# A change to a kernel

A Trainium2 kernel in Tile for eight cores. Each change is traced through the code before it is run; then its result is given, and at the end why.

## The inputs

From the reference program:

~~~python
kernel_name = 'mk_adaln_d1_jaxref_r8_506a92'
~~~

The reference program's inputs, by name, type and shape, before any split over the cores:

~~~text
L0_attn_x: bfloat16 [4, 512, 128]
L0_attn_wq: bfloat16 [128, 1024]
L0_attn_wk: bfloat16 [128, 256]
L0_attn_wv: bfloat16 [128, 256]
L0_attn_wr: bfloat16 [128, 64]
L0_attn_wo: bfloat16 [1024, 128]
L0_ffn_w_router: bfloat16 [128, 8]
L0_ffn_w_up: bfloat16 [7, 128, 512]
L0_ffn_w_gate: bfloat16 [7, 128, 512]
L0_ffn_w_down: bfloat16 [7, 512, 128]
L0_ffn_ws_up: bfloat16 [128, 512]
L0_ffn_ws_gate: bfloat16 [128, 512]
L0_ffn_ws_down: bfloat16 [512, 128]
L0_c: bfloat16 [4, 128]
L0_wmod: bfloat16 [128, 768]
~~~

## The kernel

This version passes the check below. Parts that the changes do not touch are left out, as marked.

~~~python
import math
from contextlib import ExitStack
import numpy as np
import concourse.bass as bass
from concourse import mybir
from concourse.kernels import custom_comms
DT = mybir.dt
F32, F16, BF16, F32R = DT.float32, DT.float16, DT.bfloat16, DT.float32r
ACT = mybir.ActivationFunctionType
ALU = mybir.AluOpType
AX = mybir.AxisListType
MAGIC = 12582912.0
TWO_PI = 6.283185
BIGM = 16384.0
def input_shard_spec():
    return {
        "L0_attn_x": (("core_a", "core_b"), None, None),
        "L0_attn_wq": (None, "hbm"),
        "L0_attn_wk": (None, "hbm"),
        "L0_attn_wv": (None, "hbm"),
        "L0_attn_wr": (None, "hbm"),
        "L0_attn_wo": ("hbm", None),
        "L0_c": (("core_a", "core_b"), None),
    }
def kernel(tc, ins, outs):
# ... lines 26 to 37 left out
    c32[:, 133] = MAGIC
    c16 = np.zeros((128, 384), np.float16)
    c16[:, 0:128] = np.eye(128)
    c16[:, 128:256] = np.triu(np.ones((128, 128)), 1)
    c16[:, 256:384] = 1.0
    csel = np.zeros((16, 8, 128), np.float32)
    for hl in range(2):
        for t in range(4):
            for s in range(2):
                csel[8 * hl + 4 * s + t, 4 * hl + t, 64 * s : 64 * s + 64] = 1.0
    csel_d = nc.inline_tensor(csel.reshape(16, 1024), name="cseltab")
    c32_d = nc.inline_tensor(c32, name="c32tab")
    c16_d = nc.inline_tensor(c16, name="c16tab")
    with ExitStack() as es:
        cst = es.enter_context(tc.sbuf_pool(name="cst", bufs=1))
        dram = es.enter_context(tc.tile_pool(name="dram", bufs=1, space=bass.MemoryType.DRAM))
        psW = es.enter_context(tc.psum_pool(name="psW", bufs=1))
        at = es.enter_context(ExitStack())
        psS = at.enter_context(tc.psum_pool(name="psS", bufs=3))
        psR = at.enter_context(tc.psum_pool(name="psR", bufs=2))
        psO = at.enter_context(tc.psum_pool(name="psO", bufs=2))
        pid = nc.sync.partition_id()
        g = pid % 2
        vid = nc.vector.partition_id()
        gv = vid % 2
        def ps(pool, tag, shape=(128, 512), dt=F32):
            return pool.tile(list(shape), dt, name=tag, tag=tag)
        xb = cst.tile([128, 4, 128], BF16, name="xb")
        nc.sync.dma_start(out=xb[:], in_=x_in[0].rearrange("(t p) e -> p t e", p=128))
        cc = cst.tile([128, 1], BF16, name="cc")
        nc.scalar.dma_start(out=cc[:], in_=ins["L0_c"][:, :].rearrange("o e -> e o"))
        wmod = cst.tile([128, 768], BF16, name="wmod")
        nc.scalar.dma_start(out=wmod[:], in_=ins["L0_wmod"][:, :])
        k32 = cst.tile([128, 136], F32, name="k32")
        nc.sync.dma_start(out=k32[:], in_=c32_d[:, 0:136])
        wrs = cst.tile([128, 32], BF16, name="wrs")
        nc.sync.dma_start(out=wrs[:], in_=ins["L0_attn_wr"][:, :])
        k16 = cst.tile([128, 384], F16, name="k16")
        nc.sync.dma_start(out=k16[:], in_=c16_d[:, :])
        wqs = cst.tile([128, 512], BF16, name="wqs")
        nc.sync.dma_start(out=wqs[:], in_=ins["L0_attn_wq"][:, :])
        wks = cst.tile([128, 128], BF16, name="wks")
        nc.sync.dma_start(out=wks[:], in_=ins["L0_attn_wk"][:, :])
        wvs = cst.tile([128, 128], BF16, name="wvs")
        nc.sync.dma_start(out=wvs[:], in_=ins["L0_attn_wv"][:, :])
        wos = cst.tile([128, 8, 128], BF16, name="wos")
# ... lines 84 to 86 left out
        xh = cst.tile([128, 2, 128], BF16, name="xh")
        nc.sync.dma_start(
            out=xh[:],
            in_=x_in[0, bass.ds(g * 256, 256), :].rearrange("(t p) e -> p t e", p=128),
        )
        wu = cst.tile([128, 8, 512], BF16, name="wu")
        wg = cst.tile([128, 8, 512], BF16, name="wg")
        wd = cst.tile([128, 8, 4, 128], BF16, name="wd")
        wrt = cst.tile([128, 8], BF16, name="wrt")
        id32 = k32[:, 0:128]
# ... lines 97 to 105 left out
        modc = cst.tile([128, 6], F32, name="modc")
        opc = cst.tile([128, 6], F32, name="opc")
        gab = cst.tile([128, 2, 128], F32, name="gab")
        mrow = cst.tile([128, 2, 128], F32, name="mrow")
        recv = cst.tile([128, 8, 256], F32, name="recv")
        def layernorm(wk1, src, nt, tag):
            st = wk1.tile([128, nt, 6], F32, name=tag + "st")
            mv = wk1.tile([128, nt, 2], F32, name=tag + "mv")
            sd = wk1.tile([128, nt], F32, name=tag + "sd")
            rs = wk1.tile([128, nt], F32, name=tag + "rs")
            nm = wk1.tile([128, nt], F32, name=tag + "nm")
            xn = wk1.tile([128, nt, 128], F32, name=tag + "xn")
# ... lines 118 to 132 left out
        def transpose_mod(wk1, pt, xn, nt, ica, isa, tag, wkh=None):
# ... lines 134 to 136 left out
            h32 = wk1.tile([128, n], F32, name=tag + "h32")
            hh = (wkh or wk1).tile([128, n], F16, name=tag + "hh")
            hl = (wkh or wk1).tile([128, n], F16, name=tag + "hl")
# ... lines 140 to 148 left out
        if True:
# ... lines 150 to 155 left out
            for i in range(2):
                qkt_ = wkA.tile([128, 2, 4, 512], F32R, name=f"qkt{i}")
                nc.gpsimd.memset(qkt_[64:128].bitcast(F32), 0.0)
                qktt.append(qkt_)
            ec = wk1.tile([128, 1], F32, name="ec")
# ... lines 161 to 163 left out
            rc = wk1.tile([128, 1], F32, name="rc")
            nc.vector.reciprocal(out=rc[:], in_=ec[:])
            sc = wk1.tile([128, 1], F32, name="sc")
            nc.vector.tensor_tensor(out=sc[:], in0=rc[:], in1=cc[:], op=ALU.mult)
            sc2 = wkA.tile([128, 2], F16, name="sc2")
            nc.vector.tensor_copy(out=sc2[:, 0:1], in_=sc[:])
            nc.vector.tensor_tensor(out=sc2[:, 1:2], in0=sc[:], in1=sc2[:, 0:1], op=ALU.subtract)
            pm = ps(psR, "pr")
            for j in range(6):
                nc.tensor.matmul(
                    out=pm[:, 2 * j : 2 * j + 2], lhsT=wmod[:, j * 128 : (j + 1) * 128], rhs=sc2[:],
                    start=True, stop=True,
                )
            mod2 = wk1.tile([128, 6, 2], F32, name="mod2")
# ... lines 178 to 180 left out
            _, hh, hl = transpose_mod(wk1, ps(psO, "po"), xn, 4, 1, 0, "a", wkA)
            pl = ps(psR, "pr")
# ... lines 183 to 188 left out
            lg = wk1.tile([128, 4, 8, 4], F32, name="lg")
            nc.vector.tensor_copy(out=lg[:].rearrange("p t h n -> p (t h n)"), in_=pl[:, 0:128])
            m1 = wk1.tile([128, 4, 8], F32, name="m1")
            m2 = wk1.tile([128, 4, 8], F32, name="m2")
            qmt = wk1.tile([128, 4, 8, 2, 5], F16, name="qmt")
# ... lines 194 to 199 left out
            lg2 = wk1.tile([128, 4, 8, 4], F32, name="lg2")
# ... lines 201 to 208 left out
            mem = wk1.tile([128, 4, 8, 4], F16, name="mem")
            nc.vector.tensor_tensor(out=mem[:], in0=qmt[:, :, :, 0, 0:4], in1=qmt[:, :, :, 1, 0:4], op=ALU.add)
            pc = ps(psR, "pr")
# ... lines 212 to 217 left out
            ppt = wk1.tile([128, 4, 8, 2], F16, name="ppt")
            sm = wk1.tile([128, 32, 2, 4], F32, name="sm")
# ... lines 220 to 228 left out
            wkd = wk1.tile([128, 2, 2, 4, 32], BF16, name="wkd")
# ... lines 230 to 233 left out
            wqd = wkA.tile([128, 4, 2, 2, 2, 32], BF16, name="wqd")
            def dup_wq(p):
                for lh in range(2):
                    nc.gpsimd.tensor_copy(
                        out=wqd[:, p, lh],
                        in_=wqs[:].rearrange("p (h l f) -> p h l f", l=2, f=32)[:, 2 * p : 2 * p + 2, lh, :]
                        .unsqueeze(2).to_broadcast([128, 2, 2, 32]),
                    )
            dup_wq(0)
            ppb = wk1.tile([128, 4, 4, 4, 32], F16, name="ppb")
            def spread_pos(p, eng):
                src = ppt[:].rearrange("p t h s -> p t (h s)")[:, :, 4 * p : 4 * p + 4]
                eng(out=ppb[:, p], in_=src.unsqueeze(3).to_broadcast([128, 4, 4, 32]))
            spread_pos(0, nc.vector.tensor_copy)
            for p in range(1, 4):
                spread_pos(p, nc.gpsimd.tensor_copy)
            for p in range(1, 4):
                dup_wq(p)
            pmk = ps(psR, "pr")
            for t in range(4):
                nc.tensor.matmul(
                    out=pmk[0:80, t * 128 : (t + 1) * 128],
                    lhsT=qmt[:, t].rearrange("p h s c -> p (h s c)"), rhs=id16, start=True, stop=True,
                )
            qkm = wk1.tile([80, 2, 512], F32, name="qkm")
# ... lines 259 to 262 left out
            mk_d = dram.tile([80, 2, 512], F32, name="mk_d")
            nc.sync.dma_start(out=mk_d[:], in_=qkm[:])
            kk = wkA.tile([128, 2, 2, 512], F32, name="kk")
            def project_k(kv):
                for lh in range(2):
                    pk = ps(psO, "po")
                    for i, hx in enumerate((hh, hl)):
                        nc.tensor.matmul(
                            out=pk[:], lhsT=wkd[:, kv, lh].rearrange("p r f -> p (r f)"), rhs=hx[:],
                            start=(i == 0), stop=(i == 1),
                        )
                    nc.scalar.copy(out=kk[:, kv, lh, :], in_=pk[:])
            project_k(0)
            cs = wkA.tile([128, 4, 2, 512], F32, name="cs")
            def angles(p):
                pa = ps(psS, "sc")
                for t in range(4):
                    nc.tensor.matmul(
                        out=pa[:, t * 128 : (t + 1) * 128],
                        lhsT=ppb[:, p, t].rearrange("p a f -> p (a f)"), rhs=id16, start=True, stop=True,
                    )
                a1 = wk1.tile([128, 512], F32, name="a1", bufs=2)
                if p == 0:
                    nc.vector.tensor_scalar(
                        out=a1[:], in0=pa[:], scalar1=theta, scalar2=MAGIC, op0=ALU.mult, op1=ALU.add
                    )
                    nc.vector.tensor_scalar(out=a1[:], in0=a1[:], scalar1=MAGIC, scalar2=None, op0=ALU.subtract)
                else:
                    nc.scalar.activation(out=a1[:], in_=pa[:], func=ACT.Identity, scale=theta, bias=magc)
                    nc.gpsimd.tensor_scalar(out=a1[:], in0=a1[:], scalar1=MAGIC, scalar2=None, op0=ALU.subtract)
                w, aw = cs[:, p, 1, :], cs[:, p, 0, :]
                nc.vector.scalar_tensor_tensor(
                    out=w, in0=pa[:], scalar=theta, in1=a1[:], op0=ALU.mult, op1=ALU.subtract
                )
                nc.scalar.activation(out=aw, in_=w, func=ACT.Abs)
                nc.scalar.activation(out=w, in_=w, func=ACT.Sin, scale=TWO_PI)
                nc.scalar.activation(out=aw, in_=aw, func=ACT.Sin, scale=-TWO_PI, bias=halfpi)
            angles(0)
            def rope_proj(p):
                pq = [ps(psR, "pr") for _ in range(2)]
                for lh in range(2):
                    for i, hx in enumerate((hh, hl)):
                        nc.tensor.matmul(
                            out=pq[lh][:], lhsT=wqd[:, p, lh].rearrange("p a b f -> p (a b f)"), rhs=hx[:],
                            start=(i == 0), stop=(i == 1),
                        )
                return pq
            def rope(p, pq):
                kv = p // 2
                C, S = cs[:, p, 0, :], cs[:, p, 1, :]
                stg = rq.tile([128, 2, 2, 512], F32R, name="stg", bufs=1)
                klo, khi = kk[:, kv, 0, :], kk[:, kv, 1, :]
                tk = [rq.tile([128, 512], F32, name=f"tk{i}", bufs=1) for i in range(2)]
                tq = [rq.tile([128, 512], F32, name=f"tq{i}", bufs=1) for i in range(2)]
                nc.gpsimd.tensor_tensor(out=tk[0][:], in0=khi, in1=C, op=ALU.mult)
                nc.gpsimd.tensor_tensor(out=tk[1][:], in0=klo, in1=S, op=ALU.mult)
                nc.gpsimd.tensor_tensor(out=stg[:, 1, 1, :], in0=tk[0][:], in1=tk[1][:], op=ALU.add)
                for dst, a_, b_, c_, d_, op_ in (
                    (stg[:, 0, 0, :], pq[0][:], C, pq[1][:], S, ALU.subtract),
                    (stg[:, 0, 1, :], pq[1][:], C, pq[0][:], S, ALU.add),
                    (stg[:, 1, 0, :], klo, C, khi, S, ALU.subtract),
                ):
                    nc.vector.tensor_tensor(out=tq[0][:], in0=a_, in1=b_, op=ALU.mult)
                    nc.vector.tensor_tensor(out=tq[1][:], in0=c_, in1=d_, op=ALU.mult)
                    nc.vector.tensor_tensor(out=dst, in0=tq[0][:], in1=tq[1][:], op=op_)
                qkt = qktt[p % 2]
                for r in range(4):
                    for lh in range(2):
                        nc.sync.dma_start(
                            out=qkt[32 * lh : 32 * lh + 32, :, r, :].bitcast(F32),
                            in_=stg[32 * r : 32 * r + 32, :, lh, :].bitcast(F32),
                        )
                    if r == 0:
                        nc.sync.dma_start(
                            out=qkt[64:69].bitcast(F32),
                            in_=mk_d[20 * p : 20 * p + 20].rearrange("(r c) a n -> c a r n", c=5),
                        )
            rope(0, rope_proj(0))
# ... lines 341 to 343 left out
            vv = [wkA.tile([128, 4, 2, 128], F32R, name=f"vv{s}") for s in range(2)]
            vone = wk1.tile([128, 8, 64], F32, name="vone")
            nc.gpsimd.memset(vone[:], 0.0)
            nc.gpsimd.memset(vone[:, :, 0:1], 1.0)
            for s in range(2):
                nc.gpsimd.tensor_copy(
                    out=vv[s][:].rearrange("p t k c -> p (t k) c")[:, :, 64 - 64 * s : 128 - 64 * s], in_=vone[:]
                )
            pv = ps(psR, "pr")
            for t in range(4):
                for i, hx in enumerate((hh, hl)):
                    nc.tensor.matmul(
                        out=pv[:, t * 128 : (t + 1) * 128], lhsT=hx[:, t * 128 : (t + 1) * 128], rhs=wvs[:],
                        start=(i == 0), stop=(i == 1),
                    )
# ... lines 359 to 363 left out
            wdif = wkA.tile([128, 4, 8], F32, name="wdif")
            nc.vector.tensor_tensor(out=wdif[:], in0=m2[:], in1=m1[:], op=ALU.subtract)
            late = wkA.tile([128, 1], F32, name="late")
            nc.vector.tensor_scalar(out=late[:], in0=cs[:, 3, 0, 0:1], scalar1=0.0, scalar2=None, op0=ALU.mult)
            pre.close()
            rp = at.enter_context(tc.sbuf_pool(name="rp", bufs=2))
            wor = wkA.tile([128, 8, 128], F32R, name="wor")
            ww = wkA.tile([128, 8, 2, 4], F32, name="ww")
            wsum = wkA.tile([128, 4, 8], F32, name="wsum")
            selr = wkA.tile([16, 8, 128], F32R, name="selr")
            nc.sync.dma_start(out=selr[:].rearrange("p a b -> p (a b)").bitcast(F32), in_=csel_d[:, :])
            QB = [0, 512, 1024, 1536, 2048]
            CHUNKS = (((0, 0),), ((0, 1), (0, 3)), ((1, 0),), ((1, 1), (1, 3)), ((0, 2), (1, 2)))
            base = {}
            for ci, ch in enumerate(CHUNKS):
                o = QB[ci]
                for t_, jb in ch:
                    base[t_, jb] = o
                    o += 512 - 128 * jb
            PVORDER = [(0, 0), (0, 1), (0, 3), (1, 0), (1, 1), (1, 3), (0, 2), (1, 2)]
            pw = ps(psW, "pw")
            Ps, Ys = {}, {}
            BATCH = ((0, 2), (2, 4), (4, 6), (6, 7), (7, 8))
            bof = {h: bi for bi, (h0, h1) in enumerate(BATCH) for h in range(h0, h1)}
            den = [rp.tile([8 * (h1 - h0), 128], F32, name=f"den{bi}", bufs=1) for bi, (h0, h1) in enumerate(BATCH)]
            wrow = [wkA.tile([8 * (h1 - h0), 128], F32, name=f"wr{bi}") for bi, (h0, h1) in enumerate(BATCH)]
            coef = [
                rp.tile([8 * (h1 - h0), 128], F32R, name=f"coef{bi}", bufs=1) for bi, (h0, h1) in enumerate(BATCH)
            ]
            def view(P, o0, step, cnt):
                v = P[:].rearrange("p (a b) -> p a b", b=128)
                i0, k = o0 // 128, step // 128
                return v[:, i0 : i0 + k * (cnt - 1) + 1 : k, :]
            def mask_diag(P, o0, step, cnt):
                blk = view(P, o0, step, cnt)
                nc.gpsimd.affine_select(
                    out=blk, in_=blk, compare_op=ALU.is_ge, fill=0.0, base=0,
                    pattern=[[0, cnt], [1, 128]], channel_multiplier=-1,
                )
            def qk(u, ci):
                p, r = divmod(u, 4)
                s = r % 2
                if ci == 0:
                    Ps[u] = rp.tile([128, 2560], F32R, name="P", bufs=3)
                P = Ps[u]
                qt = qktt[p % 2]
                sp = ps(psS, "sc")
                o = 0
                for t_, jb in CHUNKS[ci]:
                    n = 512 - 128 * jb
                    nc.tensor.matmul(
                        out=sp[:, o : o + n], lhsT=qt[:, 1, r - s + t_, jb * 128 : jb * 128 + 128],
                        rhs=qt[:, 0, r, jb * 128 : 512], start=True, stop=True,
                    )
                    o += n
                nc.scalar.activation(out=P[:, QB[ci] : QB[ci] + 512], in_=sp[:], func=ACT.Exp, scale=0.125)
                if ci == 3:
                    mask_diag(P, 0, 512, 4)
                    mask_diag(P, 896, 1024, 2)
                elif ci == 4:
                    mask_diag(P, 2048, 256, 2)
            pos_ = {}
            def pvm(u, lo, hi):
                p, r = divmod(u, 4)
                s, kv = r % 2, p // 2
                if lo == 0:
                    pos_[u] = ps(psO, "po")
                po, P = pos_[u], Ps[u]
                for i in range(lo, hi):
                    v, jb = PVORDER[i]
                    n = 512 - 128 * jb
                    c0 = base[v, jb]
                    nc.tensor.matmul(
                        out=po[:, jb * 128 : 512], lhsT=vv[s][:, jb, kv, :], rhs=P[:, c0 : c0 + n],
                        start=(i == 0), stop=(i == 7),
                    )
            def evac(u):
                p, r = divmod(u, 4)
                h, s = 2 * p + r // 2, r % 2
                po = pos_.pop(u)
                Ps.pop(u)
                Y = rp.tile([128, 512], F32, name=f"Y{s}", bufs=4)
                Ys[h, s] = Y
                bi = bof[h]
                row = 8 * (h - BATCH[bi][0]) + 4 * s
                if s == 0:
                    nc.scalar.copy(out=Y[0:65], in_=po[0:65])
                else:
                    nc.vector.tensor_copy(out=Y[:], in_=po[:])
                nc.gpsimd.dma_start(
                    out=den[bi][row : row + 4, :],
                    in_=Y[64 - 64 * s : 65 - 64 * s, :].rearrange("o (t c) -> o t c", t=4),
                )
            def batch_coef(bi):
                nc.vector.reciprocal(out=den[bi][:], in_=den[bi][:])
                nc.vector.tensor_tensor(out=coef[bi][:], in0=den[bi][:], in1=wrow[bi][:], op=ALU.mult)
            def post(h):
                bi = bof[h]
                nr = 8 * (BATCH[bi][1] - BATCH[bi][0])
                cb = ps(psR, "pr")
                for t in range(4):
                    nc.tensor.matmul(
                        out=cb[:, t * 128 : (t + 1) * 128], lhsT=selr[0:nr, 4 * (h - BATCH[bi][0]) + t, :],
                        rhs=coef[bi][:], start=True, stop=True,
                    )
                yT = rp.tile([128, 512], F32R, name="yT")
                for s in range(2):
                    sl = slice(64 * s, 64 * s + 64)
                    nc.vector.tensor_tensor(out=yT[sl], in0=Ys[h, s][sl], in1=cb[sl], op=ALU.mult)
                return yT
            def wo_mm(h, yT):
                for t in range(4):
                    nc.tensor.matmul(
                        out=pw[:, t * 128 : (t + 1) * 128], lhsT=yT[:, t * 128 : (t + 1) * 128],
                        rhs=wor[:, h, :], start=(h == 0 and t == 0), stop=(h == 7), skip_group_check=True,
                    )
            nc.gpsimd.tensor_copy(out=wor[:], in_=wos[:])
            nc.scalar.activation(out=wdif[:], in_=wdif[:], func=ACT.Exp, bias=late[:])
            nc.vector.tensor_scalar(out=wsum[:], in0=wdif[:], scalar1=1.0, scalar2=None, op0=ALU.add)
            nc.vector.reciprocal(out=ww[:, :, 0, :], in_=wsum[:].rearrange("p t h -> p h t"))
            nc.vector.tensor_tensor(
                out=ww[:, :, 1, :], in0=wdif[:].rearrange("p t h -> p h t"), in1=ww[:, :, 0, :], op=ALU.mult
            )
            pend = []
            with tc.manual_schedule(
                engines={mybir.EngineType.PE, mybir.EngineType.Activation, mybir.EngineType.SP}
            ):
                for u in range(17):
                    if u % 4 == 0 and u < 12:
                        rope(u // 4 + 1, rope_proj(u // 4 + 1))
                    if u == 1:
                        pwr = ps(psR, "pr")
                        for bi, (h0, h1) in enumerate(BATCH):
                            nc.tensor.matmul(
                                out=pwr[0 : 8 * (h1 - h0), 0:128],
                                lhsT=ww[:, h0:h1].rearrange("p h s t -> p (h s t)"), rhs=id32,
                                start=True, stop=True,
                            )
                            nc.vector.tensor_copy(out=wrow[bi][:], in_=pwr[0 : 8 * (h1 - h0), 0:128])
                            if bi < 4:
                                pwr = ps(psR, "pr")
                    for ci in range(5):
                        if u < 16:
                            qk(u, ci)
                        if u > 0 and ci > 0:
                            pvm(u - 1, 2 * (ci - 1), 2 * ci)
                    if u > 0:
                        evac(u - 1)
                    for bi, (h0, h1) in enumerate(BATCH):
                        if u == 2 * h1 + 2 and u < 16:
                            batch_coef(bi)
                        for h in range(h0, h1):
                            if u == 2 * h1 + 2 + (h - h0) and u < 16:
                                pend.append((h, post(h)))
                    if len(pend) > 1 or (pend and u == 15):
                        h, y = pend.pop(0)
                        wo_mm(h, y)
                    if u == 16:
                        for bi in (2, 3, 4):
                            h0, h1 = BATCH[bi]
                            if 2 * h1 + 2 >= 16:
                                batch_coef(bi)
                            for h in range(h0, h1):
                                if 2 * h1 + 2 + (h - h0) >= 16:
                                    pend.append((h, post(h)))
                                if len(pend) > 1:
                                    wo_mm(*pend.pop(0))
                        while pend:
                            wo_mm(*pend.pop(0))
                    if u == 3:
                        nc.sync.dma_start(out=wrt[:], in_=ins["L0_ffn_w_router"][:, :])
                        nc.sync.dma_start(out=wg[:, 7, :], in_=ins["L0_ffn_ws_gate"][:, :])
                        nc.sync.dma_start(out=wu[:, 7, :], in_=ins["L0_ffn_ws_up"][:, :])
                    if u in (5, 6, 7):
                        e0, e1 = ((0, 2), (2, 5), (5, 7))[u - 5]
                        nc.sync.dma_start(
                            out=wg[:, e0:e1, :], in_=ins["L0_ffn_w_gate"][e0:e1].rearrange("e d h -> d e h")
                        )
                        nc.sync.dma_start(
                            out=wu[:, e0:e1, :], in_=ins["L0_ffn_w_up"][e0:e1].rearrange("e d h -> d e h")
                        )
                    if u in (9, 10, 11, 12):
                        for e in range(2 * (u - 9), 2 * (u - 9) + 2):
                            src = ins["L0_ffn_w_down"][e] if e < 7 else ins["L0_ffn_ws_down"][:, :]
                            nc.sync.dma_start(out=wd[:, e], in_=src.rearrange("(c p) e -> p c e", p=128))
                    if u == 8:
                        pg = ps(psR, "pr")
                        scb = rp.tile([128, 2, 128], F16, name="scb", bufs=1)
                        for i in range(2):
                            nc.vector.tensor_scalar(
                                out=scb[:, i, :], in0=one16, scalar1=sc2[:, i : i + 1], scalar2=None, op0=ALU.mult
                            )
                        for j, col in enumerate((2, 5, 4, 3)):
# ... lines 557 to 561 left out
                        gsg = rp.tile([128, 256], F32, name="gsg", bufs=1)
                        gmx = rp.tile([128, 256], F32, name="gmx", bufs=1)
# ... lines 564 to 574 left out
                        nc.vector.tensor_scalar(
                            out=mrow[:, 0, :], in0=pg[:, 256:384], scalar1=1.0, scalar2=None, op0=ALU.add
                        )
                        nc.vector.tensor_copy(out=mrow[:, 1, :], in_=pg[:, 384:512])
                    if u == 10:
                        part = rq.tile([128, 8, 256], F32, name="part", tag="stg")
                        nc.gpsimd.memset(part[:], 0.0)
            nc.vector.tensor_copy(
                out=part[:, bass.ds((vid // 2) * 2 + (1 - gv), 1), :].rearrange("p o c -> p (o c)"),
                in_=pw[:, bass.ds((1 - gv) * 256, 256)],
            )
            with tc.collective(replica_groups=[list(range(8))], shared_outs=[recv[:]], sems=1) as cx:
                (rsem,) = cx.sems
                inc = cx.remote_dma_broadcast_einops(recv[:], part[:], remote_sem=rsem, rearrange="R p S f -> S p R f")
                cx.wait_inc(rsem, inc, acquire=[recv[:]])
        x1 = cst.tile([128, 2, 128], F32, name="x1")
        nc.vector.tensor_tensor(
            out=x1[:].rearrange("p t e -> p (t e)"), in0=pw[:, bass.ds(gv * 256, 256)],
            in1=recv[:, bass.ds((vid // 2) * 2 + (1 - gv), 1), :].rearrange("p o c -> p (o c)"), op=ALU.add,
        )
        at.close()
        wk1 = es.enter_context(tc.sbuf_pool(name="wk2", bufs=1))
        psF = es.enter_context(tc.psum_pool(name="psF", bufs=7))
        nc.vector.tensor_tensor(
            out=x1[:], in0=x1[:], in1=gab[:, 0:1, :].to_broadcast([128, 2, 128]), op=ALU.mult
# ... lines 600 to 603 left out
        h2b = wk1.tile([128, 256], BF16, name="h2b")
        nc.vector.tensor_copy(out=h2b[:], in_=h2[:])
        ht = wk1.tile([128, 2, 128], F32, name="ht")
        htb = wk1.tile([128, 2, 128], BF16, name="htb")
# ... lines 608 to 613 left out
        idb = wk1.tile([128, 128], BF16, name="idb")
        nc.gpsimd.tensor_copy(out=idb[:], in_=id16)
        pr = ps(psF, "f")
# ... lines 617 to 622 left out
        rl = wk1.tile([128, 2, 8], F32, name="rl")
        nc.vector.tensor_copy(out=rl[:].rearrange("p t e -> p (t e)"), in_=pr[:, 0:16])
        rm = wk1.tile([128, 2], F32, name="rm")
        nc.vector.tensor_reduce(out=rm[:], in_=rl[:], op=ALU.max, axis=AX.X)
        rmb = rm[:].unsqueeze(2).to_broadcast([128, 2, 8])
        sel = wk1.tile([128, 2, 8], BF16, name="sel")
        rd = wk1.tile([128, 2, 8], F32, name="rd")
        nc.vector.tensor_tensor(out=sel[:], in0=rl[:], in1=rmb, op=ALU.is_equal)
        dsel = wk1.tile([128, 2, 7, 128], BF16, name="dsel")
# ... lines 632 to 637 left out
        wgt = wk1.tile([128, 2, 8], F32, name="wgt")
        rsum = wk1.tile([128, 2], F32, name="rsum")
        def gate_up(srcs, tag):
            acts = []
            for c2 in range(2):
# ... lines 643 to 651 left out
                sg = wk1.tile([128, 512], BF16, name=f"sg{tag}{c2}")
                nc.scalar.activation(out=sg[:], in_=pgt[:], func=ACT.Silu)
                pa = wk1.tile([128, 512], BF16, name=f"pa{tag}{c2}")
# ... lines 655 to 657 left out
        with tc.manual_schedule(engines={mybir.EngineType.Activation}):
# ... lines 659 to 666 left out
            hm = wk1.tile([128, 7, 256], BF16, name="hm")
# ... lines 668 to 688 left out
        acc = wk1.tile([128, 2, 128], F32, name="acc")
        ob = wk1.tile([128, 2, 128], BF16, name="ob")
        allo = wk1.tile([128, 2, 8, 128], BF16, name="allo")
# ... lines 692 to 721 left out
~~~

## The check

Each version is built for the chip and then run in the instruction-level simulator with its race detector on. The run must end, and the outputs must be finite and agree with the reference within bounds. A version can fail by a data race, a semaphore race, a deadlock, NaN or inf, wrong values, a read of memory that it has not written, or a refusal by the build. The simulator fills memory that was never written with NaN and refuses most reads of bytes that still belong to an earlier tile. Tile gives a tile its slot at its first write; tiles of one tag take their slots in the order in which the code first writes them, while other ready work may be reordered; a deadlock over slots is found when the kernel is built.

## Change 1, to the kernel above

~~~diff
--- before.py
+++ after.py
@@ -40,12 +40,6 @@
     c16[:, 0:128] = np.eye(128)
     c16[:, 128:256] = np.triu(np.ones((128, 128)), 1)
     c16[:, 256:384] = 1.0
-    csel = np.zeros((16, 8, 128), np.float32)
-    for hl in range(2):
-        for t in range(4):
-            for s in range(2):
-                csel[8 * hl + 4 * s + t, 4 * hl + t, 64 * s : 64 * s + 64] = 1.0
-    csel_d = nc.inline_tensor(csel.reshape(16, 1024), name="cseltab")
     c32_d = nc.inline_tensor(c32, name="c32tab")
     c16_d = nc.inline_tensor(c16, name="c16tab")
     with ExitStack() as es:
@@ -54,7 +48,7 @@
         psW = es.enter_context(tc.psum_pool(name="psW", bufs=1))
         at = es.enter_context(ExitStack())
         psS = at.enter_context(tc.psum_pool(name="psS", bufs=3))
-        psR = at.enter_context(tc.psum_pool(name="psR", bufs=2))
+        psR = at.enter_context(tc.psum_pool(name="psR", bufs=1))
         psO = at.enter_context(tc.psum_pool(name="psO", bufs=2))
         pid = nc.sync.partition_id()
         g = pid % 2
@@ -93,6 +87,16 @@
         wg = cst.tile([128, 8, 512], BF16, name="wg")
         wd = cst.tile([128, 8, 4, 128], BF16, name="wd")
         wrt = cst.tile([128, 8], BF16, name="wrt")
+        nc.sync.dma_start(out=wrt[:], in_=ins["L0_ffn_w_router"][:, :])
+        nc.sync.dma_start(out=wg[:, 7, :], in_=ins["L0_ffn_ws_gate"][:, :])
+        nc.sync.dma_start(out=wu[:, 7, :], in_=ins["L0_ffn_ws_up"][:, :])
+        for e0, e1 in ((0, 4), (4, 7)):
+            nc.sync.dma_start(out=wg[:, e0:e1, :], in_=ins["L0_ffn_w_gate"][e0:e1].rearrange("e d h -> d e h"))
+            nc.sync.dma_start(out=wu[:, e0:e1, :], in_=ins["L0_ffn_w_up"][e0:e1].rearrange("e d h -> d e h"))
+        def load_wd():
+            for e in range(8):
+                src = ins["L0_ffn_w_down"][e] if e < 7 else ins["L0_ffn_ws_down"][:, :]
+                nc.sync.dma_start(out=wd[:, e], in_=src.rearrange("(c p) e -> p c e", p=128))
         id32 = k32[:, 0:128]
         theta = k32[:, 128:129]
         kma = k32[:, 129:130]
@@ -168,7 +172,7 @@
             sc2 = wkA.tile([128, 2], F16, name="sc2")
             nc.vector.tensor_copy(out=sc2[:, 0:1], in_=sc[:])
             nc.vector.tensor_tensor(out=sc2[:, 1:2], in0=sc[:], in1=sc2[:, 0:1], op=ALU.subtract)
-            pm = ps(psR, "pr")
+            pm = ps(psO, "po")
             for j in range(6):
                 nc.tensor.matmul(
                     out=pm[:, 2 * j : 2 * j + 2], lhsT=wmod[:, j * 128 : (j + 1) * 128], rhs=sc2[:],
@@ -249,7 +253,7 @@
                 spread_pos(p, nc.gpsimd.tensor_copy)
             for p in range(1, 4):
                 dup_wq(p)
-            pmk = ps(psR, "pr")
+            pmk = ps(psS, "sc")
             for t in range(4):
                 nc.tensor.matmul(
                     out=pmk[0:80, t * 128 : (t + 1) * 128],
@@ -298,46 +302,72 @@
                 nc.scalar.activation(out=w, in_=w, func=ACT.Sin, scale=TWO_PI)
                 nc.scalar.activation(out=aw, in_=aw, func=ACT.Sin, scale=-TWO_PI, bias=halfpi)
             angles(0)
-            def rope_proj(p):
-                pq = [ps(psR, "pr") for _ in range(2)]
+            def rope_tiles():
+                return rq.tile([128, 2, 2, 512], F32R, name="stg", bufs=1)
+            def rope_proj(p, dst, c0, n):
                 for lh in range(2):
                     for i, hx in enumerate((hh, hl)):
                         nc.tensor.matmul(
-                            out=pq[lh][:], lhsT=wqd[:, p, lh].rearrange("p a b f -> p (a b f)"), rhs=hx[:],
-                            start=(i == 0), stop=(i == 1),
+                            out=dst[:, lh, 0:n], lhsT=wqd[:, p, lh].rearrange("p a b f -> p (a b f)"),
+                            rhs=hx[:, c0 : c0 + n], start=(i == 0), stop=(i == 1),
                         )
-                return pq
-            def rope(p, pq):
+            def rope_q(p, stg, pq, c0, n):
+                C, S = cs[:, p, 0, c0 : c0 + n], cs[:, p, 1, c0 : c0 + n]
+                ta = rq.tile([128, 2, n], F32, name=f"ta{n}", bufs=1)
+                tb = rq.tile([128, 2, n], F32, name=f"tb{n}", bufs=1)
+                q = stg[:, 0, :, c0 : c0 + n]
+                for lh in range(2):
+                    nc.vector.tensor_tensor(out=tb[:, lh, :], in0=pq[:, 1 - lh, 0:n], in1=S, op=ALU.mult)
+                if n == 512:
+                    for lh in range(2):
+                        nc.vector.tensor_tensor(out=ta[:, lh, :], in0=pq[:, lh, 0:n], in1=C, op=ALU.mult)
+                else:
+                    nc.vector.tensor_tensor(
+                        out=ta[:], in0=pq[:, :, 0:n], in1=C.unsqueeze(1).to_broadcast([128, 2, n]), op=ALU.mult
+                    )
+                nc.vector.tensor_tensor(out=q[:, 0, :], in0=ta[:, 0, :], in1=tb[:, 0, :], op=ALU.subtract)
+                nc.vector.tensor_tensor(out=q[:, 1, :], in0=ta[:, 1, :], in1=tb[:, 1, :], op=ALU.add)
+            tk = [rq.tile([128, 512], F32, name=f"tk{i}", bufs=1) for i in range(4)]
+            def kparts(p):
                 kv = p // 2
-                C, S = cs[:, p, 0, :], cs[:, p, 1, :]
-                stg = rq.tile([128, 2, 2, 512], F32R, name="stg", bufs=1)
-                klo, khi = kk[:, kv, 0, :], kk[:, kv, 1, :]
-                tk = [rq.tile([128, 512], F32, name=f"tk{i}", bufs=1) for i in range(2)]
-                tq = [rq.tile([128, 512], F32, name=f"tq{i}", bufs=1) for i in range(2)]
-                nc.gpsimd.tensor_tensor(out=tk[0][:], in0=khi, in1=C, op=ALU.mult)
-                nc.gpsimd.tensor_tensor(out=tk[1][:], in0=klo, in1=S, op=ALU.mult)
-                nc.gpsimd.tensor_tensor(out=stg[:, 1, 1, :], in0=tk[0][:], in1=tk[1][:], op=ALU.add)
-                for dst, a_, b_, c_, d_, op_ in (
-                    (stg[:, 0, 0, :], pq[0][:], C, pq[1][:], S, ALU.subtract),
-                    (stg[:, 0, 1, :], pq[1][:], C, pq[0][:], S, ALU.add),
-                    (stg[:, 1, 0, :], klo, C, khi, S, ALU.subtract),
-                ):
-                    nc.vector.tensor_tensor(out=tq[0][:], in0=a_, in1=b_, op=ALU.mult)
-                    nc.vector.tensor_tensor(out=tq[1][:], in0=c_, in1=d_, op=ALU.mult)
-                    nc.vector.tensor_tensor(out=dst, in0=tq[0][:], in1=tq[1][:], op=op_)
+                return kk[:, kv, 0, :], kk[:, kv, 1, :], cs[:, p, 0, :], cs[:, p, 1, :]
+            def rope_k_pool(p, stg, i):
+                klo, khi, C, S = kparts(p)
+                if i == 0:
+                    nc.gpsimd.tensor_tensor(out=tk[0][:], in0=khi, in1=S, op=ALU.mult)
+                elif i == 1:
+                    nc.gpsimd.tensor_tensor(out=tk[1][:], in0=klo, in1=S, op=ALU.mult)
+                elif i == 2:
+                    nc.gpsimd.tensor_tensor(out=tk[2][:], in0=khi, in1=C, op=ALU.mult)
+                else:
+                    nc.gpsimd.tensor_tensor(out=stg[:, 1, 1, :], in0=tk[1][:], in1=tk[2][:], op=ALU.add)
+            def rope_k_dve(p, stg):
+                klo, khi, C, S = kparts(p)
+                nc.vector.tensor_tensor(out=tk[3][:], in0=klo, in1=C, op=ALU.mult)
+                nc.vector.tensor_tensor(out=stg[:, 1, 0, :], in0=tk[3][:], in1=tk[0][:], op=ALU.subtract)
+            def rope_mask(p):
+                nc.sync.dma_start(
+                    out=qktt[p % 2][64:69].bitcast(F32),
+                    in_=mk_d[20 * p : 20 * p + 20].rearrange("(r c) a n -> c a r n", c=5),
+                )
+            def rope_dma(p, stg, rs):
                 qkt = qktt[p % 2]
-                for r in range(4):
+                for r in rs:
                     for lh in range(2):
                         nc.sync.dma_start(
                             out=qkt[32 * lh : 32 * lh + 32, :, r, :].bitcast(F32),
                             in_=stg[32 * r : 32 * r + 32, :, lh, :].bitcast(F32),
                         )
-                    if r == 0:
-                        nc.sync.dma_start(
-                            out=qkt[64:69].bitcast(F32),
-                            in_=mk_d[20 * p : 20 * p + 20].rearrange("(r c) a n -> c a r n", c=5),
-                        )
-            rope(0, rope_proj(0))
+            pq0 = psW.tile([128, 2, 512], F32, name="pw", tag="pw")
+            rope_proj(0, pq0, 0, 512)
+            stg0 = rope_tiles()
+            rope_mask(0)
+            for i in range(4):
+                rope_k_pool(0, stg0, i)
+            rope_q(0, stg0, pq0, 0, 512)
+            rope_k_dve(0, stg0)
+            rope_dma(0, stg0, range(4))
+            load_wd()
             project_k(1)
             for p in range(1, 4):
                 angles(p)
@@ -349,7 +379,7 @@
                 nc.gpsimd.tensor_copy(
                     out=vv[s][:].rearrange("p t k c -> p (t k) c")[:, :, 64 - 64 * s : 128 - 64 * s], in_=vone[:]
                 )
-            pv = ps(psR, "pr")
+            pv = ps(psO, "po")
             for t in range(4):
                 for i, hx in enumerate((hh, hl)):
                     nc.tensor.matmul(
@@ -367,11 +397,9 @@
             nc.vector.tensor_scalar(out=late[:], in0=cs[:, 3, 0, 0:1], scalar1=0.0, scalar2=None, op0=ALU.mult)
             pre.close()
             rp = at.enter_context(tc.sbuf_pool(name="rp", bufs=2))
-            wor = wkA.tile([128, 8, 128], F32R, name="wor")
+            wor = [wkA.tile([128, 8, 130], F32R, name=f"wor{s}") for s in range(2)]
             ww = wkA.tile([128, 8, 2, 4], F32, name="ww")
             wsum = wkA.tile([128, 4, 8], F32, name="wsum")
-            selr = wkA.tile([16, 8, 128], F32R, name="selr")
-            nc.sync.dma_start(out=selr[:].rearrange("p a b -> p (a b)").bitcast(F32), in_=csel_d[:, :])
             QB = [0, 512, 1024, 1536, 2048]
             CHUNKS = (((0, 0),), ((0, 1), (0, 3)), ((1, 0),), ((1, 1), (1, 3)), ((0, 2), (1, 2)))
             base = {}
@@ -381,15 +409,8 @@
                     base[t_, jb] = o
                     o += 512 - 128 * jb
             PVORDER = [(0, 0), (0, 1), (0, 3), (1, 0), (1, 1), (1, 3), (0, 2), (1, 2)]
-            pw = ps(psW, "pw")
             Ps, Ys = {}, {}
-            BATCH = ((0, 2), (2, 4), (4, 6), (6, 7), (7, 8))
-            bof = {h: bi for bi, (h0, h1) in enumerate(BATCH) for h in range(h0, h1)}
-            den = [rp.tile([8 * (h1 - h0), 128], F32, name=f"den{bi}", bufs=1) for bi, (h0, h1) in enumerate(BATCH)]
-            wrow = [wkA.tile([8 * (h1 - h0), 128], F32, name=f"wr{bi}") for bi, (h0, h1) in enumerate(BATCH)]
-            coef = [
-                rp.tile([8 * (h1 - h0), 128], F32R, name=f"coef{bi}", bufs=1) for bi, (h0, h1) in enumerate(BATCH)
-            ]
+            acc = wkA.tile([128, 4, 128], F32, name="acc")
             def view(P, o0, step, cnt):
                 v = P[:].rearrange("p (a b) -> p a b", b=128)
                 i0, k = o0 // 128, step // 128
@@ -442,111 +463,95 @@
                 h, s = 2 * p + r // 2, r % 2
                 po = pos_.pop(u)
                 Ps.pop(u)
-                Y = rp.tile([128, 512], F32, name=f"Y{s}", bufs=4)
-                Ys[h, s] = Y
-                bi = bof[h]
-                row = 8 * (h - BATCH[bi][0]) + 4 * s
+                Y = rp.tile([128, 512], F32R, name=f"Y{s}", bufs=2)
+                Ys[u] = Y
                 if s == 0:
                     nc.scalar.copy(out=Y[0:65], in_=po[0:65])
                 else:
                     nc.vector.tensor_copy(out=Y[:], in_=po[:])
-                nc.gpsimd.dma_start(
-                    out=den[bi][row : row + 4, :],
-                    in_=Y[64 - 64 * s : 65 - 64 * s, :].rearrange("o (t c) -> o t c", t=4),
-                )
-            def batch_coef(bi):
-                nc.vector.reciprocal(out=den[bi][:], in_=den[bi][:])
-                nc.vector.tensor_tensor(out=coef[bi][:], in0=den[bi][:], in1=wrow[bi][:], op=ALU.mult)
-            def post(h):
-                bi = bof[h]
-                nr = 8 * (BATCH[bi][1] - BATCH[bi][0])
-                cb = ps(psR, "pr")
+            pw_ = {}
+            def wo_mm(u, ts):
+                p, r = divmod(u, 4)
+                h, s = 2 * p + r // 2, r % 2
+                if u not in pw_:
+                    pw_[u] = psW.tile([128, 2, 512], F32, name="pw", tag="pw")
+                kd = 65 if s == 0 else 128
+                for t in ts:
+                    nc.tensor.matmul(
+                        out=pw_[u][:, t // 2, (t % 2) * 130 : (t % 2) * 130 + 130],
+                        lhsT=Ys[u][0:kd, t * 128 : (t + 1) * 128], rhs=wor[s][0:kd, h, :], start=True, stop=True,
+                    )
+            def combine(u):
+                p, r = divmod(u, 4)
+                h, s = 2 * p + r // 2, r % 2
+                pw = pw_.pop(u)
+                Ys.pop(u)
+                cf = rp.tile([128, 2, 2], F32, name="cf", bufs=2)
+                den = pw[:, :, 0:260].rearrange("p a (b c) -> p a b c", c=130)[:, :, :, 128]
+                nc.vector.reciprocal(out=cf[:], in_=den)
+                nc.vector.tensor_tensor(
+                    out=cf[:], in0=cf[:], in1=ww[:, h, s, :].rearrange("p (a b) -> p a b", b=2), op=ALU.mult
+                )
                 for t in range(4):
-                    nc.tensor.matmul(
-                        out=cb[:, t * 128 : (t + 1) * 128], lhsT=selr[0:nr, 4 * (h - BATCH[bi][0]) + t, :],
-                        rhs=coef[bi][:], start=True, stop=True,
-                    )
-                yT = rp.tile([128, 512], F32R, name="yT")
-                for s in range(2):
-                    sl = slice(64 * s, 64 * s + 64)
-                    nc.vector.tensor_tensor(out=yT[sl], in0=Ys[h, s][sl], in1=cb[sl], op=ALU.mult)
-                return yT
-            def wo_mm(h, yT):
-                for t in range(4):
-                    nc.tensor.matmul(
-                        out=pw[:, t * 128 : (t + 1) * 128], lhsT=yT[:, t * 128 : (t + 1) * 128],
-                        rhs=wor[:, h, :], start=(h == 0 and t == 0), stop=(h == 7), skip_group_check=True,
-                    )
-            nc.gpsimd.tensor_copy(out=wor[:], in_=wos[:])
+                    src = pw[:, t // 2, (t % 2) * 130 : (t % 2) * 130 + 128]
+                    sc_ = cf[:, t // 2, t % 2 : t % 2 + 1]
+                    if u == 0:
+                        nc.vector.tensor_scalar(out=acc[:, t, :], in0=src, scalar1=sc_, scalar2=None, op0=ALU.mult)
+                    else:
+                        nc.vector.scalar_tensor_tensor(
+                            out=acc[:, t, :], in0=src, scalar=sc_, in1=acc[:, t, :], op0=ALU.mult, op1=ALU.add
+                        )
+            for s in range(2):
+                lo, dr = (64, 64) if s == 0 else (0, 0)
+                nc.vector.memset(wor[s][lo : lo + 64].bitcast(F32), 0.0)
+                nc.vector.memset(wor[s][:, :, 128:130].bitcast(F32), 0.0)
+                nc.vector.memset(wor[s][dr : dr + 1, :, 128:129].bitcast(F32), 1.0)
+                nc.gpsimd.tensor_copy(
+                    out=wor[s][64 * s : 64 * s + 64, :, 0:128], in_=wos[64 * s : 64 * s + 64]
+                )
             nc.scalar.activation(out=wdif[:], in_=wdif[:], func=ACT.Exp, bias=late[:])
             nc.vector.tensor_scalar(out=wsum[:], in0=wdif[:], scalar1=1.0, scalar2=None, op0=ALU.add)
             nc.vector.reciprocal(out=ww[:, :, 0, :], in_=wsum[:].rearrange("p t h -> p h t"))
             nc.vector.tensor_tensor(
                 out=ww[:, :, 1, :], in0=wdif[:].rearrange("p t h -> p h t"), in1=ww[:, :, 0, :], op=ALU.mult
             )
-            pend = []
+            stg = stg0
             with tc.manual_schedule(
-                engines={mybir.EngineType.PE, mybir.EngineType.Activation, mybir.EngineType.SP}
+                engines={
+                    mybir.EngineType.PE, mybir.EngineType.Activation, mybir.EngineType.SP,
+                    mybir.EngineType.DVE, mybir.EngineType.Pool,
+                }
             ):
-                for u in range(17):
-                    if u % 4 == 0 and u < 12:
-                        rope(u // 4 + 1, rope_proj(u // 4 + 1))
-                    if u == 1:
-                        pwr = ps(psR, "pr")
-                        for bi, (h0, h1) in enumerate(BATCH):
-                            nc.tensor.matmul(
-                                out=pwr[0 : 8 * (h1 - h0), 0:128],
-                                lhsT=ww[:, h0:h1].rearrange("p h s t -> p (h s t)"), rhs=id32,
-                                start=True, stop=True,
-                            )
-                            nc.vector.tensor_copy(out=wrow[bi][:], in_=pwr[0 : 8 * (h1 - h0), 0:128])
-                            if bi < 4:
-                                pwr = ps(psR, "pr")
+                rope_k_pool(1, None, 0)
+                for u in range(18):
+                    np_, k = u // 4 + 1, u % 4
+                    live = np_ < 4 and u < 16
+                    if live and k < 2:
+                        pq = psR.tile([128, 2, 256], F32, name="pr", tag="pr")
+                        rope_proj(np_, pq, 256 * k, 256)
+                        if k == 0:
+                            stg = rope_tiles()
+                            rope_mask(np_)
+                        rope_q(np_, stg, pq, 256 * k, 256)
+                    if live and k == 2:
+                        rope_k_dve(np_, stg)
+                        rope_dma(np_, stg, range(4))
                     for ci in range(5):
                         if u < 16:
                             qk(u, ci)
-                        if u > 0 and ci > 0:
+                        if 0 < u < 17 and ci > 0:
                             pvm(u - 1, 2 * (ci - 1), 2 * ci)
-                    if u > 0:
+                        if u > 1 and ci in (1, 3):
+                            wo_mm(u - 2, (ci - 1, ci))
+                    if u > 1:
+                        combine(u - 2)
+                    if 0 < u < 17:
                         evac(u - 1)
-                    for bi, (h0, h1) in enumerate(BATCH):
-                        if u == 2 * h1 + 2 and u < 16:
-                            batch_coef(bi)
-                        for h in range(h0, h1):
-                            if u == 2 * h1 + 2 + (h - h0) and u < 16:
-                                pend.append((h, post(h)))
-                    if len(pend) > 1 or (pend and u == 15):
-                        h, y = pend.pop(0)
-                        wo_mm(h, y)
-                    if u == 16:
-                        for bi in (2, 3, 4):
-                            h0, h1 = BATCH[bi]
-                            if 2 * h1 + 2 >= 16:
-                                batch_coef(bi)
-                            for h in range(h0, h1):
-                                if 2 * h1 + 2 + (h - h0) >= 16:
-                                    pend.append((h, post(h)))
-                                if len(pend) > 1:
-                                    wo_mm(*pend.pop(0))
-                        while pend:
-                            wo_mm(*pend.pop(0))
-                    if u == 3:
-                        nc.sync.dma_start(out=wrt[:], in_=ins["L0_ffn_w_router"][:, :])
-                        nc.sync.dma_start(out=wg[:, 7, :], in_=ins["L0_ffn_ws_gate"][:, :])
-                        nc.sync.dma_start(out=wu[:, 7, :], in_=ins["L0_ffn_ws_up"][:, :])
-                    if u in (5, 6, 7):
-                        e0, e1 = ((0, 2), (2, 5), (5, 7))[u - 5]
-                        nc.sync.dma_start(
-                            out=wg[:, e0:e1, :], in_=ins["L0_ffn_w_gate"][e0:e1].rearrange("e d h -> d e h")
-                        )
-                        nc.sync.dma_start(
-                            out=wu[:, e0:e1, :], in_=ins["L0_ffn_w_up"][e0:e1].rearrange("e d h -> d e h")
-                        )
-                    if u in (9, 10, 11, 12):
-                        for e in range(2 * (u - 9), 2 * (u - 9) + 2):
-                            src = ins["L0_ffn_w_down"][e] if e < 7 else ins["L0_ffn_ws_down"][:, :]
-                            nc.sync.dma_start(out=wd[:, e], in_=src.rearrange("(c p) e -> p c e", p=128))
-                    if u == 8:
+                    if live and k < 3:
+                        rope_k_pool(np_, stg, k + 1)
+                    if k == 3 and np_ < 3:
+                        rope_k_pool(np_ + 1, None, 0)
+                    if u == 6:
                         pg = ps(psR, "pr")
                         scb = rp.tile([128, 2, 128], F16, name="scb", bufs=1)
                         for i in range(2):
@@ -577,11 +582,11 @@
                         )
                         nc.vector.tensor_copy(out=mrow[:, 1, :], in_=pg[:, 384:512])
                     if u == 10:
-                        part = rq.tile([128, 8, 256], F32, name="part", tag="stg")
+                        part = rq.tile([128, 8, 256], F32, name="part", tag="part")
                         nc.gpsimd.memset(part[:], 0.0)
             nc.vector.tensor_copy(
                 out=part[:, bass.ds((vid // 2) * 2 + (1 - gv), 1), :].rearrange("p o c -> p (o c)"),
-                in_=pw[:, bass.ds((1 - gv) * 256, 256)],
+                in_=acc[:, bass.ds((1 - gv) * 2, 2), :].rearrange("p t e -> p (t e)"),
             )
             with tc.collective(replica_groups=[list(range(8))], shared_outs=[recv[:]], sems=1) as cx:
                 (rsem,) = cx.sems
@@ -589,7 +594,7 @@
                 cx.wait_inc(rsem, inc, acquire=[recv[:]])
         x1 = cst.tile([128, 2, 128], F32, name="x1")
         nc.vector.tensor_tensor(
-            out=x1[:].rearrange("p t e -> p (t e)"), in0=pw[:, bass.ds(gv * 256, 256)],
+            out=x1[:].rearrange("p t e -> p (t e)"), in0=acc[:, bass.ds(gv * 2, 2), :].rearrange("p t e -> p (t e)"),
             in1=recv[:, bass.ds((vid // 2) * 2 + (1 - gv), 1), :].rearrange("p o c -> p (o c)"), op=ALU.add,
         )
         at.close()
~~~

### Trace

1. The hunks in order.
 - Constants: `csel` and `csel_d` go.
 - `psR` falls from 2 buffers to 1; `psW` keeps `bufs=1`.
 - FFN loads into `wrt`, `wg` and `wu` move to the front, and `load_wd()` fills `wd` after rope 0.
 - `pm` and `pv` move to tag "po" of `psO`; `pmk` moves to "sc" of `psS`.
 - Rope is split into `rope_proj`, `rope_q`, `rope_k_pool` (steps 0 to 3), `rope_k_dve`, `rope_mask` and `rope_dma`, with tiles `stg`, `ta`, `tb` and four `tk`. Head pair 0 projects into a `psW` tile `[128, 2, 512]`.
 - `wor` becomes two `[128, 8, 130]` tiles; `selr`, `den`, `wrow` and `coef` go; an SBUF `acc` arrives.
 - `Y` becomes F32R with 2 buffers; `wo_mm` and `combine` work per `u` through `psW` tag "pw".
 - The loop runs 18 trips, and DVE and Pool join the manual schedule.
 - `part` gets its own tag; `part` and `x1` read `acc` instead of PSUM.

2. Front loads. `wrt`, `wg` and `wu` are allocated just above. The slices 7, 0:4 and 4:7 cover all eight experts. `load_wd` writes `wd` for e = 0..7, so every slice is still filled. Closed by those ranges.

3. New output projection, u=0 (h=0, s=0). `evac(0)` at trip 1 writes `Y[0:65]`; `wo_mm(0, ...)` at trip 2 reads `Ys[u][0:kd, ...]` with kd=65. In `wor[0]`, rows 0 to 63 hold weights, rows 64 to 127 are zeroed, columns 128:130 are zeroed, and row 64 column 128 becomes 1. The denominator is in row 64, because `vone` sits at columns 64:128 for s=0. For s=1, kd=128, rows 0:64 are zero, row 0 column 128 is 1, and the denominator is in row 0. Column 128 therefore yields the denominator. Each matmul writes 130 columns, at 0 or 130, within one 512-word bank, so no output crosses a bank.

4. Does a later `start=True` spoil a neighbour in the bank? The Trainium skill's PSUM page says that such a matmul clears bits and leaves unwritten data alone. Each `wo_mm` matmul is a complete group, and in `rope_proj` the lh=0 group ends before lh=1 starts. Nothing needs the cleared bits.

5. `combine`. At trip 2 it handles u=0 and writes `acc` with a plain multiply; trips 3 to 17 add u=1..15. `den` gives shape [2, 2], and `ww[:, h, s, :]` split by b=2 gives the same. Each vector instruction has one tensor from PSUM and the other from SBUF. `acc` is complete at trip 17, where `wo_mm(15)` runs while `qk` and `pvm` are skipped. The later FFN `acc` rebinds the name only after `x1` has read the old tile. Closed.

6. Rope tiles through the loop. `rope_k_pool(1, None, 0)` before the loop writes `tk[0] = khi*S`; `stg` is unused there, so None is harmless.
 - Trip 0: np_=1, k=0. `stg = rope_tiles()` takes a new tile of the one-buffer tag. `rope_q` writes `stg[:, 0, :, 0:256]`. At the trip's end `rope_k_pool(np_, stg, k + 1)` runs step 1, into `tk[1]`.
 - Trip 1: `rope_q` writes `stg[:, 0, :, 256:512]`; the end runs step 2, into `tk[2]`.
 - Trip 2: k=2. At the top `rope_k_dve` writes `stg[:, 1, 0, :]` and then `rope_dma(np_, stg, range(4))` is issued. The end of that trip runs step 3, `out=stg[:, 1, 1, :]`.

7. Is `stg[:, 1, 1, :]` written before the DMA that reads it? The DMA's source is `stg[32 * r : 32 * r + 32, :, lh, :]`, with the second dimension whole and lh = 0, 1. For lh=1 it includes `stg[:, 1, 1, :]`. Its only writer for this tile is step 3, which comes after the DMA in program order. Dependencies follow that order, so the write waits for the read and not the reverse. In `stg0` all four Pool steps precede `rope_dma`, so pair 0 is right. For pair 1 the bytes are those of slot 0 that `stg0` last used and that the new tile has not written. This is a read of an earlier tile's bytes, on every schedule; trips 6 and 10 repeat it for pairs 2 and 3. The finding belongs to class G, if the kernel builds.

8. PSUM banks while `at` is open. "sc" 3, "pr" 1 (`[128, 2, 256]` F32 is 2 KiB per partition, and `pg` is the same size), "po" 2, and "pw" 2 because `[128, 2, 512]` F32 is 4 KiB. The sum is 8 of 8 banks, which fits.

9. PSUM banks afterwards. `psW = es.enter_context(...)` is opened on `es`, not on `at`. `at.close()` therefore frees `psS`, `psR` and `psO` only. Then `psF = es.enter_context(tc.psum_pool(name="psF", bufs=7))` opens on `es` too, and `ps(psF, "f")` draws `[128, 512]` F32, one bank per slot. Before the change this was 1 + 7 = 8 banks. Now it is 2 + 7 = 9 banks, or 4,096 + 14,336 = 18,432 bytes per partition against the 16,384 that the skill's PSUM page gives. Does anything release `psW` sooner? It is entered before `at` on `es`, and `es` ends after the kernel body. No hunk alters `bufs=7`. The pool cannot be placed: a space refusal while building.

10. Remaining places. SBUF: `rq` gains the `ta`/`tb` pairs, two more `tk` and a separate `part` and loses the two `tq`, while `rp` loses `yT`, `den`, `coef` and half of `Y`; the total cannot be formed from the printed lines. The slot for "pw" passes from `pq0`, read by `rope_q(0)`, to u=0, then to each next u after `combine`; on PE at trip 3, the first write waits for `combine(0)`, whose inputs were issued at trip 2, so no cycle appears. `pg` at u=6 takes the single "pr" slot after trip 5's `rope_q`, and its printed readers come before trip 8's `rope_proj`. The internals of `layernorm`, `transpose_mod` and `gate_up` are left out and nothing rests on them.

11. Weighing. Two faults are certain by the printed lines. The `stg` read would show only in a run, at the DMA of trip 2. The PSUM overflow is met while the kernel is built, before any simulation, so it ranks first. The remaining doubt is whether the builder reserves all seven "f" slots; were it lenient, the stale `stg` read would be met instead. The forecast is a refusal for lack of PSUM space.

Verdict before the run: the build refuses it (chance of passing: 3 in 100).

### Result

The version was refused by the build.

~~~text
ValueError: Not enough space for pool "psF" with 14 kb per partition, max_allocated=0 in MemoryType.PSUM. There was 6 banks left
Pool allocated at kernel.py:666
~~~

## Trying a fix

Step 9 found it. The "14 kb" of "psF" are its seven 2 KiB slots, and "6 banks left" are eight less the two of `psW`. The repair frees `psW` at `at.close()`. Step 7's early `rope_dma` is mended too, behind Pool step 3.

~~~diff
--- before.py
+++ after.py
@@ -46,6 +46,6 @@
         cst = es.enter_context(tc.sbuf_pool(name="cst", bufs=1))
         dram = es.enter_context(tc.tile_pool(name="dram", bufs=1, space=bass.MemoryType.DRAM))
-        psW = es.enter_context(tc.psum_pool(name="psW", bufs=1))
         at = es.enter_context(ExitStack())
+        psW = at.enter_context(tc.psum_pool(name="psW", bufs=1))
         psS = at.enter_context(tc.psum_pool(name="psS", bufs=3))
         psR = at.enter_context(tc.psum_pool(name="psR", bufs=1))
@@ -536,4 +536,5 @@
                     if live and k == 2:
                         rope_k_dve(np_, stg)
+                    if live and k == 3:
                         rope_dma(np_, stg, range(4))
                     for ci in range(5):
~~~

After `at.close()` all eight banks are free and `psF` takes seven; both later consumers read `acc` in SBUF. At trips 3, 7 and 11 the DMA follows all writers of `stg` and precedes the next pair's `qk`. The risks are a use of `psW` in a left-out line and the SBUF total, which is large and cannot be closed from the printed lines. Neither looks likely, since SBUF pools opened before "psF" drew no message. Chance of passing: 82 in 100.

The patched version passed the check.

The passing run confirms that the pools fit and that the left-out lines manage with `psW` on `at`, which the forecast had named as a risk; it was not run on a chip. The patch cures the shortage and gives up nothing of the change. Moving `rope_dma` cures the `stg` read by the code, though no run tested it alone. Issuing step 3 ahead of `rope_dma` in trip 2 would also put the write before the read.

## Why change 1 failed

The deciding rule is that a pool holds its banks until the exit stack it was entered on closes; it comes from the code and the message, with the eight banks from the Trainium skill's PSUM page. Before the change, the one-bank `pw` tile kept the outer `psW` harmless.

The second fault rests on program order: a read waits only for writes issued before it. The old `rope` issued every write of `stg` before its DMAs.

On a chip. The build refuses this version, so no program exists and nothing reaches a chip.

The trace in hindsight. Step 9 decided it, and its count holds. The builder does reserve all seven slots, which settles the doubt left in step 11.

One sentence of step 5 is too wide by the printed code: in `combine` the product of `cf` and `ww` reads two SBUF tensors, and the reciprocal reads one PSUM tensor alone. No instruction there reads two tensors from PSUM, so the point it served stands.

Steps 6 and 7 named a second fault, the early `rope_dma` for pairs 1 to 3. No run showed how the simulator would report that read. Step 10 left the SBUF total open; the pass shows that it fits.

To carry over. When a change widens a PSUM tile or otherwise enlarges a PSUM pool, recount the eight banks at every point where that pool is open together with others, later pools included, not only among the pools opened beside it.
